# A change to a kernel

A Trainium2 kernel in raw Bass. Each change is traced through the code before it is run; then its result is given, and at the end why.

## The inputs

From the reference program:

~~~python
kernel_name = 'mk_seq_preln_d1_jaxref_r8_3dfc24'
~~~

The reference program's inputs, by name, type and shape:

~~~text
L0_attn_x: float32 [4, 1024, 256]
L0_attn_Wq: float32 [256, 256]
L0_attn_Wk: float32 [256, 256]
L0_attn_Wv: float32 [256, 256]
L0_attn_Wo: float32 [256, 256]
L0_attn_Wb: float32 [256, 16]
L0_ffn_gate_w: float32 [8, 256]
L0_ffn_w_gate: float32 [8, 256, 176]
L0_ffn_w_up: float32 [8, 256, 176]
L0_ffn_w_down: float32 [8, 176, 256]
L0_ffn_sw_gate: float32 [256, 704]
L0_ffn_sw_up: float32 [256, 704]
L0_ffn_sw_down: float32 [704, 256]
L0_ffn_shared_gate_w: float32 [256, 1]
~~~

## The kernel

This version passes the check below. Parts that the changes do not touch are left out, as marked.

~~~python
from contextlib import ExitStack
import concourse.bass as bass
import numpy as np
from concourse import mybir
from concourse.alu_op_type import AluOpType as ALU
F32 = mybir.dt.float32
BF16 = mybir.dt.bfloat16
ACT = mybir.ActivationFunctionType
AX = mybir.AxisListType.X
P = 128
NB, N, D, H, HD = 4, 1024, 256, 16, 16
CT = 32
NC = N // CT
SUB = 16
NQ = N // P
NG = H // 4
E, I, IS = 8, 176, 704
IT = E * I + IS
NI = -(-IT // P)
LAST = IT - P * (NI - 1)
GP = 4
TG = 512
NTG = NB * N // TG
HALF = D // 2
TERMS = 6
QROWS = TERMS * HD
SROWS = QROWS + 3
NEG = -1.0e30
Q_PARTS = (0, 0, 1, 1, 2, 0)
K_PARTS = (0, 1, 0, 1, 0, 2)
class Memory:
    pass
def flat(ap):
    return ap.rearrange("p a b -> p (a b)")
def bc(ap, axis, n):
    shape = list(ap.shape)
    shape.insert(axis, n)
    return ap.unsqueeze(axis).broadcast_to(shape)
def hold(engine, semaphore, value, held):
    engine.wait_ge(semaphore, value)
    engine.sem_inc(held, 1)
# ... lines 42 to 52 left out
        def _(sp):
            for k in range(4):
                for b in range(NB):
                    sp.dma_start(m.x[32 * b:32 * b + 32, 8 * k:8 * k + 8, :],
                                 m.x_in[b].rearrange("(c i) d -> i c d", i=CT)[:, 8 * k:8 * k + 8, :]) \
                        .then_inc(m.x_loaded[k], 16)
        @block.scalar
        def _(act):
            for dst, src in loads:
                act.dma_start(dst, src).then_inc(m.const_loaded, 16)
            act.wait_ge(m.ln_ready, NC + 2)
            nc.scalar.activation(m.rstd[:], m.rstd[:], ACT.Sqrt).then_inc(m.ln_sqrt, 1)
# ... lines 65 to 82 left out
def projections(nc, m):
    bank = m.bank
# ... lines 85 to 188 left out
        def _(act):
            act.wait_ge(m.k_ss, 5)
            nc.scalar.activation(m.rn[:], m.rn[:], ACT.Sqrt).then_inc(m.k_sqrt, 1)
            nc.scalar.activation(m.beta[:], m.beta[:], ACT.Exp, scale=-1.0).then_inc(m.k_sqrt, 1)
        @block.gpsimd
        def _(pool):
            pool.wait_ge(m.k_beta, 3)
            for j in range(4):
                pool.wait_ge(m.k_norm, j + 1)
                for c in range(8 * j, 8 * j + 8):
                    last = nc.gpsimd.tensor_tensor(
                        m.sq[:, c, :].rearrange("p (h e) -> p h e", h=H), k_all[:, c],
                        bc(m.beta[:, c, :], 2, HD), ALU.mult)
                last.then_inc(m.k_kb, 1)
        @block.sync
        def _(sp):
            sp.wait_ge(m.k_q, 1)
            sp.dma_start(m.q_dram, m.q[:]).then_inc(m.k_stored, 16)
            for j in range(4):
                sp.wait_ge(m.k_kb, j + 1)
                sp.dma_start(m.kb_dram[:, 8 * j:8 * j + 8, :], m.sq[:, 8 * j:8 * j + 8, :]).then_inc(m.k_stored, 16)
            sp.wait_ge(m.k_stored, 16 * 5)
def triangular_inverses(nc, m):
    bank = m.bank
    solve_steps = 2 + 4 * (SUB - 1)
    with nc.Block() as block:
        @block.gpsimd
        def _(pool):
            with pool.Fori(0, NC // 2 // GP) as gg:
                for i in range(2 * GP):
                    c = gg * (2 * GP) + i
                    hold(pool, m.g_kt, c + 1, m.held_pool)
                    nc.gpsimd.tensor_copy(m.kc[:], m.kv[:, bass.ds(c, 1), 0, :].rearrange("p a d -> p (a d)")) \
                        .then_inc(m.g_kc, 1)
                hold(pool, m.x_back, gg * GP + GP + 1, m.held_pool)
                nc.gpsimd.tensor_copy(m.xt[:, bass.ds(gg * GP, GP), :], m.xb[:]).then_inc(m.x_copy, 1)
# ... lines 225 to 243 left out
        def _(act):
            with act.Fori(0, NC // 2) as g:
                for u in range(2):
# ... lines 247 to 257 left out
                    for k in range(2):
                        src = m.psum[:, 4:8, 64 * k:64 * k + 64].rearrange("p j (s t) -> p j s t", s=2)
                        dst = m.gs[:].rearrange("p (t u k j s) -> p u k j s t", t=32, u=2, k=2, j=4)[:, u, k]
                        nc.scalar.copy(dst, src).then_inc(m.g_out, 1)
        @block.vector
        def _(dve):
            xl = m.xl[:].rearrange("p g (i k) -> p g i k", i=32)
            gram = m.gram[:].rearrange("p (j i) -> p i j", j=32)
            with dve.Fori(0, NC // 2 // GP) as gg:
                n = 0
                base = gg * solve_steps
# ... lines 269 to 303 left out
def recurrence(nc, m):
    bank = m.bank
# ... lines 306 to 318 left out
    def steps(pe, c, u, more):
# ... lines 320 to 322 left out
        parts = [range(0, 6), range(6, 11), range(11, 16)]
# ... lines 324 to 351 left out
    with nc.Block() as block:
# ... lines 353 to 417 left out
        def _(dve):
            nc.vector.memset(m.s[:], 0.0).then_inc(m.r_s, 1)
            with dve.Fori(0, NC // 2) as g:
                for u in range(2):
                    c = g * 2 + u
                    dve.wait_ge(m.r_wu, 4 * c + 4)
                    for s in range(2):
                        dve.wait_ge(m.r_ws, 2 * c + s + 1)
                        dve.wait_ge(m.r_vo, 2 * c + s + 1)
                        split = "p (k j e) -> p k j e"
                        nc.vector.tensor_tensor(
                            m.vn[:, s].rearrange(split, k=2, j=4), m.wu[:, u, 1].rearrange(split, k=2, j=4),
                            m.psum[:, 4:8, 0:64].rearrange("p j (k e) -> p k j e", k=2),
                            ALU.subtract).then_inc(m.r_vn, 1)
                        dve.wait_ge(m.r_ds, 2 * c + s + 3)
                        nc.vector.tensor_tensor(
                            m.ds[:], m.psum[:, 4:8, 64:128].rearrange("p b (k e) -> p b k e", k=2),
                            bc(bc(m.pairmask[:, 0:32], 1, 2), 1, NB), ALU.mult).then_inc(m.r_dsm, 1)
                        dve.wait_ge(m.r_dsm, 2 * c + s + 1)
                        nc.vector.tensor_tensor(m.s[:], m.s[:], m.ds[:], ALU.add).then_inc(m.r_s, 1)
        @block.sync
        def _(sp):
# ... lines 440 to 726 stand in the diff
        @block.sync
        def _(sp):
            loads = [
                (m.gt[:], m.router_w.rearrange("(k p) e -> p k e", p=P)),
                (m.sel32[:], m.c_sel), (m.key[:], m.c_key),
# ... lines 732 to 734 left out
            for k in range(2):
                for dst, src in ((m.wg, m.w_gate), (m.wu_ffn, m.w_up)):
                    loads.append((dst[:, k, 0:E * I].rearrange("p (e i) -> p e i", e=E),
# ... lines 738 to 743 left out
            for i, (dst, src) in enumerate(loads):
                sp.dma_start(dst, src).then_inc(m.f_gate if i == 0 else m.f_const, 16)
            with sp.Fori(0, NTG // 2) as ss:
                for u in range(2):
                    sp.wait_ge(m.f_xn, ss * 2 + u + 1)
                    sp.dma_start(m.xg[:, u], m.x1_dram[:, bass.ds(ss * 8 + 4 * u, 4), :]).then_inc(m.f_x[u], 16)
# ... lines 750 to 811 left out
        def _(pool):
            with pool.Fori(0, NTG // 2) as ss:
                for u in range(2):
                    s = ss * 2 + u
                    pool.wait_ge(m.f_te, s * 2 + 3)
                    nc.gpsimd.tensor_copy(m.xt2[:, :, bass.ds(s * TG, TG)], m.xs[:, u]).then_inc(m.f_copy, 1)
def router(nc, m):
    NT = NB * NQ
    le, ex, gate = m.lg[:, :, 0:E], m.ex[:], m.lg[:, :, E]
    with nc.Block() as block:
        @block.gpsimd
        def _(pool):
            nc.gpsimd.tensor_copy(m.sel[:], m.sel32[:])
        @block.vector
        def _(dve):
            n = 0
            def step(instruction):
# ... lines 829 to 865 left out
        def _(act):
            act.wait_ge(m.t_dve, 2)
            nc.scalar.activation(ex, ex, ACT.Exp).then_inc(m.t_exp, 1)
            nc.scalar.activation(gate, gate, ACT.Exp, scale=-1.0).then_inc(m.t_exp, 1)
        @block.tensor
        def _(pe):
            pe.wait_ge(m.t_dve, 5 + 8 + 5 + 5 + 5)
            for t in range(NT):
                last = nc.tensor.transpose(m.bank16(t // 8)[0:3 * (E + 1), P * (t % 8):P * (t % 8) + P],
                                           m.cparts[:, t].rearrange("p r e -> p (r e)"), m.ident16[:])
                if t % 8 == 7:
                    last.then_inc(m.t_turn, 1)
def experts(nc, m):
    bank = m.bank
    def before(s, n):
        return s * NI + n - 1 if n >= 2 else s * NI
    with nc.Block() as block:
        @block.sync
        def _(sp):
            with sp.Fori(0, NTG) as s:
                sp.wait_ge(m.e_st, s * 16 + 1)
                sp.dma_start(m.xg[:, 0], m.x1_dram[:, bass.ds(s * 4, 4), :]).then_inc(m.e_x, 16)
                sp.wait_ge(m.e_y, s * 2 + 3)
                sp.dma_start(m.out_seq[:, bass.ds(s * 4, 4), :], m.xg[:, 0]).then_inc(m.e_st, 16)
            sp.wait_ge(m.e_st, 16 * NTG + 1)
        @block.tensor
        def _(pe):
            def up(s, n):
                pe.wait_ge(m.e_h, before(s, n) + 1)
                f = slice(P * n, P * n + P)
                tokens = bass.ds(s * TG, TG)
# ... lines 897 to 918 left out
        def _(act):
            with act.Fori(0, NTG) as s:
                for n in range(NI):
                    act.wait_ge(m.e_g, s * NI + n + 1)
                    act.wait_ge(m.e_h, before(s, n) + 1)
                    nc.scalar.activation(m.sg[:, n % 2, :], bank(3 * (n % 2))[:], ACT.Silu).then_inc(m.e_s, 1)
        @block.vector
        def _(dve):
            with dve.Fori(0, NTG) as s:
                for n in range(NI):
                    dve.wait_ge(m.e_s, s * NI + n + 1)
                    nc.vector.tensor_tensor(m.sg[:, n % 2, :], m.sg[:, n % 2, :], bank(3 * (n % 2) + 1)[:],
                                            ALU.mult).then_inc(m.e_t, 1)
                    dve.wait_ge(m.e_t, s * NI + n + 1)
                    dve.wait_ge(m.e_d, before(s, n) + 1)
                    nc.vector.tensor_tensor(m.h[:, n % 2, :], m.sg[:, n % 2, :], bank(3 * (n % 2) + 2)[:],
                                            ALU.mult).then_inc(m.e_h, 1)
                dve.wait_ge(m.e_d, s * NI + NI + 1)
                dve.wait_ge(m.e_x, s * 16 + 16)
                for i in range(2):
                    x = flat(m.xg[:, 0, 2 * i:2 * i + 2, :])
                    nc.vector.tensor_tensor(x, bank(6 + i)[:], x, ALU.add).then_inc(m.e_y, 1)
def layer(nc, ins, consts, out):
    m = Memory()
    (m.x_in, m.Wq, m.Wk, m.Wv, m.wo_dram, m.Wb, m.w_gate, m.w_up, m.w_down, m.sw_gate, m.sw_up, m.sw_down,
     m.router_w) = ins
    (m.c_cos, m.c_sin, m.c_ident, m.c_rowmask, m.c_pairmask, m.c_masks, m.c_sel, m.c_key) = consts
    m.x_seq = m.x_in.rearrange("b (t p) d -> p (b t) d", p=P)
    m.out_seq = out.rearrange("b (t p) d -> p (b t) d", p=P)
    m.wo_dram = m.wo_dram.rearrange("(k p) n -> p k n", p=P)
    def dram(name, shape, dt=F32):
        return nc.dram_tensor(name, shape, dt, kind="Internal").ap()
    m.q_dram = dram("q_dram", [P, NC, D])
# ... lines 952 to 958 stand in the diff
        m.const_loaded, m.const_done, m.ln_ready, m.ln_sqrt, m.ln_done, m.bn_done = sems("const_loaded const_done ln_ready ln_sqrt ln_done bn_done")
        m.p_xn, m.p_xt, m.p_xte, m.p_qk, m.p_rot, m.p_rope, m.p_v = sems("p_xn p_xt p_xte p_qk p_rot p_rope p_v")
        m.k_q, m.k_sq, m.k_ss, m.k_sqrt, m.k_beta, m.k_lane, m.k_norm = sems("k_q k_sq k_ss k_sqrt k_beta k_lane k_norm")
        m.k_kb, m.k_stored = sems("k_kb k_stored")
        m.g_kc, m.g_kt, m.g_kt1, m.g_kt2, m.g_mm, m.g_out, m.g_tr = sems("g_kc g_kt g_kt1 g_kt2 g_mm g_out g_tr")
# ... lines 964 to 971 stand in the diff
        m.o_mm, m.o_bn = sems("o_mm o_bn")
        m.f_gate, m.f_pad, m.f_const, m.f_xn, m.f_copy, m.f_ln, m.f_sqrt = sems("f_gate f_pad f_const f_xn f_copy f_ln f_sqrt")
        m.f_t, m.f_lg, m.f_lge, m.f_te = sems("f_t f_lg f_lge f_te")
        m.t_dve, m.t_exp, m.t_turn, m.t_out = sems("t_dve t_exp t_turn t_out")
        m.e_st, m.e_x, m.e_y, m.e_h, m.e_g, m.e_d, m.e_t = sems("e_st e_x e_y e_h e_g e_d e_t")
        m.e_s, = sems("e_s")
# ... lines 978 to 985 stand in the diff
        m.a_loaded = sems("a_loaded0 a_loaded1 a_loaded2")
        m.f_x = sems("f_x0 f_x1")
        m.psum = whole.enter_context(nc.psum_tensor("psum", [P, 8, 512], F32))[:]
        m.bank = lambda i: m.psum[:, i, :]
        m.bank16 = lambda i: m.psum[:, i, :].bitcast(BF16)
        def sb(stack, name, shape, dt=F32):
            return stack.enter_context(nc.sbuf_tensor(name, shape, dt))[:]
        m.ident = sb(whole, "ident", [P, P])
        m.ident16 = sb(whole, "ident16", [P, P], BF16)
# ... lines 995 to 997 left out
        m.stats2 = sb(whole, "stats2", [P, NC, 6])
        with ExitStack() as first:
# ... lines 1000 to 1021 left out
            with ExitStack() as stack:
# ... lines 1023 to 1035 left out
                with ExitStack() as inner:
# ... lines 1037 to 1043 left out
                    m.s = sb(inner, "s", [P, NB, 2, 32])
                    m.ds = sb(inner, "ds", [P, NB, 2, 32])
                    m.v = m.q
                    recurrence(nc, m)
        with ExitStack() as stack:
# ... lines 1049 to 1075 stand in the diff
            m.wg = sb(stack, "wg", [P, 2, NI * P])
            m.wu_ffn = sb(stack, "wu_ffn", [P, 2, NI * P])
            m.wd = sb(stack, "wd", [P, NI, D])
            m.gt = sb(stack, "gt", [P, 2, E + 1])
            m.sel32 = sb(stack, "sel32", [3 * (E + 1), NI, P])
# ... lines 1081 to 1100 left out
def constants():
# ... lines 1102 to 1105 left out
    pair = np.zeros((P, 34), np.float32)
    pair[:, 0:32] = (p[:, None] % 32 // HD) == (np.arange(32)[None, :] // HD)
    pair[:, 32], pair[:, 33] = p % 32 < HD, p % 32 >= HD
    unit = np.arange(NI * P)
# ... lines 1110 to 1142 left out
~~~

## The check

Each version is built for the chip and then run in the instruction-level simulator with its race detector on. The run must end, and the outputs must be finite and agree with the reference within bounds. A version can fail by a data race, a semaphore race, a deadlock, NaN or inf, wrong values, a read of memory that it has not written, or a refusal by the build. The simulator fills memory that was never written with NaN and refuses most reads of bytes that still belong to an earlier tile.

## Change 1, to the kernel above

~~~diff
--- before.py
+++ after.py
@@ -440,287 +440,328 @@
             sp.wait_ge(m.r_v, NC + 1)
             sp.dma_start(m.v_dram, m.v[:]).then_inc(m.r_stored, 16)
             sp.wait_ge(m.r_stored, 16)
-def split_and_stack(wait, engine, stack, x, rest, parts, done, base):
+def split_and_stack(pool, held, stack, x, rest, parts, done, base):
     term = [[t for t in range(TERMS) if parts[t] == k] for k in range(3)]
     n = 0
     for k in range(3):
-        out = stack[:, :, term[k][0], :]
+        out = stack[:, :, :, term[k][0], :]
         source = x if k == 0 else rest
         if n:
-            wait(done, base + n)
-        engine.tensor_copy(out, source).then_inc(done, 1)
+            hold(pool, done, base + n, held)
+        pool.tensor_copy(out, source).then_inc(done, 1)
         n += 1
-        wait(done, base + n)
+        hold(pool, done, base + n, held)
         if k < 2:
-            engine.tensor_tensor(rest, source, out, ALU.subtract).then_inc(done, 1)
+            pool.tensor_tensor(rest, source, out, ALU.subtract).then_inc(done, 1)
             n += 1
         for t in term[k][1:]:
-            engine.tensor_copy(stack[:, :, t, :], out).then_inc(done, 1)
+            pool.tensor_copy(stack[:, :, :, t, :], out).then_inc(done, 1)
             n += 1
     return n
 STACK_STEPS = 3 + 2 + 3
-def attention_operands(nc, m, seq):
-    bank16 = m.bank16
+FILLS = 8
+MAX_TILES = [(j, t) for i in range(NQ // 2) for j in range(4) for t in (NQ - 1 - i, i)]
+PIECES = [(j, t, a, min(a + 512, P * t + P)) for j, t in MAX_TILES for a in range(0, P * t + P, 512)]
+NP = len(PIECES)
+STEPS = 4 * NQ
+MAX_STEPS = STEPS - 8
+PARTS_STEP = MAX_STEPS + 2
+FILL_STEPS = [MAX_STEPS, MAX_STEPS + 1] + [PARTS_STEP + 1 + i for i in range(FILLS - 2)]
+FILL_BANKS = (6, 7, 7, 6, 7, 6, 7, 6)
+MAX_OPS = 6
+def attention(nc, m):
+    bank, bank16 = m.bank, m.bank16
+    def everywhere(engine, iteration):
+        iteration(-1, NG - 2, False, True)
+        iteration(-1, NG - 1, True, True)
+        with engine.Fori(0, NB - 1) as seq:
+            for g in range(NG):
+                iteration(seq, g, True, True)
+        for g in range(NG):
+            iteration(NB - 1, g, g < NG - 1, g < NG - 2)
+    def scores(n):
+        return flat(m.psum[:, 2 * (n % 2):2 * (n % 2) + 2, :])
+    sums = flat(m.psum[:, 4:6, :])
     with nc.Block() as block:
         @block.sync
         def _(sp):
-            for i, (dst, src) in enumerate(((m.kn, m.kb_dram), (m.qn, m.q_dram), (m.vn2, m.v_dram))):
-                for cc in range(4):
-                    rows = src.rearrange("(b i) (t c) d -> c b i t d", b=NB, c=4)[cc, bass.ds(seq, 1)]
-                    sp.dma_start(dst[32 * cc:32 * cc + 32], rows.rearrange("b i t d -> (b i) t d")) \
-                        .then_inc(m.a_loaded[i], 16)
-            hold(sp, m.a_loaded[2], seq * 64 + 64, m.held_sp)
+            def load(buffers, seq):
+                for i in buffers:
+                    dst, src = ((m.kn, m.kb_dram), (m.qn, m.q_dram), (m.vn2, m.v_dram))[i]
+                    for cc in range(4):
+                        rows = src.rearrange("(b i) (t c) d -> c b i t d", b=NB, c=4)[cc, bass.ds(seq, 1)]
+                        sp.dma_start(dst[32 * cc:32 * cc + 32], rows.rearrange("b i t d -> (b i) t d")) \
+                            .then_inc(m.a_loaded[i], 16)
+            def iteration(seq, g, maxima, operands):
+                unit = seq * NG + g
+                if g == NG - 2 and operands and not isinstance(seq, int):
+                    sp.wait_ge(m.a_q, (unit + 2) * STACK_STEPS)
+                    sp.wait_ge(m.a_k, (unit + 2) * STACK_STEPS)
+                    load((1, 0), seq + 1)
+                    sp.wait_ge(m.v_vg, unit + 2)
+                    load((2,), seq + 1)
+                if g == 0:
+                    sp.dma_start(m.xres[:], m.x_seq[:, bass.ds(seq * NQ, NQ), :]).then_inc(m.o_x, 16)
+                if maxima:
+                    sp.wait_ge(m.m_rows, unit + 2)
+                    sp.dma_start(m.max_dram, m.mrows[:]).then_inc(m.m_out, 16)
+                    sp.wait_ge(m.m_out, unit * 16 + 32)
+                    h = 4 * ((g + 1) % NG)
+                    sp.dma_start(m.qs[QROWS:SROWS, h:h + 4, :], m.max_dram.rearrange("(r h) t -> r h t", r=3)) \
+                        .then_inc(m.m_in, 16)
+                    hold(sp, m.m_in, unit * 16 + 32, m.held_sp)
+                if g == NG - 1 and not (isinstance(seq, int) and seq < 0):
+                    for t in range(NQ):
+                        sp.wait_ge(m.o_x1, seq * NQ + t + 2)
+                        sp.dma_start(m.x1_dram[:, bass.ds(seq * NQ + t, 1), :], m.xres[:, t:t + 1, :]) \
+                            .then_inc(m.o_st, 16)
+                    hold(sp, m.o_st, seq * (16 * NQ) + 16 * NQ, m.held_sp)
+            load((1, 0, 2), 0)
+            sp.dma_start(m.wo[:], m.wo_dram).then_inc(m.a_const, 16)
+            sp.dma_start(m.masks[:], m.c_masks).then_inc(m.a_const, 16)
+            everywhere(sp, iteration)
+        @block.gpsimd
+        def _(pool):
+            def iteration(seq, g, maxima, operands):
+                unit = seq * NG + g
+                if maxima:
+                    if g == NG - 1:
+                        hold(pool, m.a_loaded[2], seq * 64 + 128, m.held_pool)
+                    if not isinstance(seq, int) or seq >= 0:
+                        hold(pool, m.v_o, unit * NQ + 2, m.held_pool)
+                    h = 4 * ((g + 1) % NG)
+                    nc.gpsimd.tensor_copy(
+                        m.vg[:, (g + 1) % 2, :, :, 0:HD],
+                        m.vn2[:, :, HD * h:HD * h + 64].rearrange("p t (j e) -> p t j e", j=4)).then_inc(m.v_vg, 1)
+                if operands:
+                    if not isinstance(seq, int) or seq >= 0:
+                        hold(pool, m.a_t, unit * FILLS + FILLS, m.held_pool)
+                    h = 4 * ((g + 2) % NG)
+                    for i, stage, source, parts, done in ((1, m.stage_q, m.qn, Q_PARTS, m.a_q),
+                                                          (0, m.stage_k, m.kn, K_PARTS, m.a_k)):
+                        if g == NG - 2:
+                            hold(pool, m.a_loaded[i], seq * 64 + 128, m.held_pool)
+                        split_and_stack(nc.gpsimd, m.held_pool, stage[:, g % 2],
+                                        source[:, :, HD * h:HD * h + 64].rearrange("p t (j e) -> p t j e", j=4),
+                                        m.rest[:], parts, done, (unit + 2) * STACK_STEPS)
+            nc.gpsimd.memset(m.vg[:], 0.0).then_inc(m.a_vg, 1)
+            pool.wait_ge(m.a_vg, 1)
+            nc.gpsimd.memset(m.vg[:, :, :, :, HD:HD + 1], 1.0).then_inc(m.a_vg, 1)
+            everywhere(pool, iteration)
+        @block.tensor
+        def _(pe):
+            def iteration(seq, g, maxima, operands):
+                unit = seq * NG + g
+                now, after, later = 4 * g, 4 * ((g + 1) % NG), 4 * ((g + 2) % NG)
+                first = isinstance(seq, int) and seq < 0
+                def score(kt, j):
+                    pe.wait_ge(m.v_exp, unit * STEPS + 4 * kt + j + 1)
+                    if kt == 0 and j == 0:
+                        pe.wait_ge(m.m_in, unit * 16 + 16)
+                    out = scores(j)
+                    k = m.ks[0:SROWS, now + j, P * kt:P * kt + P]
+                    cuts = [P * kt, 512, N] if kt < 4 else [P * kt, N]
+                    for a, z in zip(cuts, cuts[1:]):
+                        last = nc.tensor.matmul(out[:, a:z], k, m.qs[0:SROWS, now + j, a:z],
+                                                start=True, stop=a != P * kt)
+                        if a == P * kt:
+                            last = nc.tensor.matmul(out[:, a:a + P], m.ident16[:], m.mask_kq[:],
+                                                    start=False, stop=True)
+                    last.then_inc(m.v_s, 1)
+                def values(kt, piece):
+                    a, z = max(512 * piece, P * kt), 512 * piece + 512
+                    if a >= z:
+                        return
+                    pe.wait_ge(m.v_exp, unit * STEPS + 4 * kt + 6)
+                    if kt == 0:
+                        pe.wait_ge(m.v_read, unit + 1)
+                        pe.wait_ge(m.v_vg, unit + 1)
+                        if g == 0:
+                            pe.wait_ge(m.o_x1, seq * NQ + 1)
+                    for j in range(4):
+                        last = nc.tensor.matmul(sums[32 * j:32 * j + 32, a:z], m.vg[:, g % 2, kt, j, :],
+                                                m.p[:, 4 * (kt % 2) + j, a:z], start=kt == 0,
+                                                stop=kt == 4 * piece + 3)
+                    if piece == 1:
+                        last.then_inc(m.v_o, 1)
+                def maximum(i):
+                    j, t, a, z = PIECES[i]
+                    if i < 2:
+                        pe.wait_ge(m.a_e, unit * FILLS + 2 * FILLS)
+                    else:
+                        pe.wait_ge(m.m_max, (unit + 1) * NP + i - 1)
+                    out = bank(6 + i % 2)[:, 0:z - a]
+                    diagonal = z == P * t + P
+                    last = nc.tensor.matmul(out, m.qs[0:QROWS, after + j, P * t:P * t + P],
+                                            m.ks[0:QROWS, after + j, a:z], start=True, stop=not diagonal)
+                    if diagonal:
+                        last = nc.tensor.matmul(out[:, z - a - P:z - a], m.ident16[:], m.mask_qk[:],
+                                                start=False, stop=True)
+                    last.then_inc(m.m_s, 1)
+                def maxima_parts():
+                    pe.wait_ge(m.m_part, (unit + 2) * MAX_OPS)
+                    if operands:
+                        pe.wait_ge(m.a_e, (unit + 2) * FILLS + 1)
+                    for t in range(NQ):
+                        last = nc.tensor.transpose(bank16(6)[0:12, P * t:P * t + P],
+                                                   m.mparts[:, t].rearrange("p r h -> p (r h)"), m.ident16[:])
+                    last.then_inc(m.m_t, 1)
+                def fill(n):
+                    staged, stage = ((m.a_q, m.stage_q), (m.a_k, m.stage_k))[n // 4]
+                    if n % 4 == 0:
+                        pe.wait_ge(staged, (unit + 3) * STACK_STEPS)
+                    done = (unit + 2) * FILLS
+                    if n < 2:
+                        if maxima:
+                            pe.wait_ge(m.m_max, (unit + 1) * NP + NP - 1 + n)
+                    elif n == 3 and maxima:
+                        pe.wait_ge(m.m_rows, unit + 2)
+                    else:
+                        pe.wait_ge(m.a_e, done + (n if n == 2 else n - 1 if n > 3 else 1))
+                    for j in range(4):
+                        for i in range(2):
+                            last = nc.tensor.transpose(
+                                bank16(FILL_BANKS[n])[0:QROWS, P * (2 * j + i):P * (2 * j + i + 1)],
+                                stage[:, g % 2, 2 * (n % 4) + i, j].rearrange("p r e -> p (r e)"), m.ident16[:])
+                    last.then_inc(m.a_t, 1)
+                tiles = 0
+                for kt in range(NQ + 1):
+                    for j in range(4):
+                        step = 4 * kt + j
+                        if kt < NQ and not first:
+                            score(kt, j)
+                        if maxima:
+                            while tiles < min(NP, -(-NP * (step + 1) // MAX_STEPS)):
+                                maximum(tiles)
+                                tiles += 1
+                            if step == PARTS_STEP:
+                                maxima_parts()
+                        if operands and step in FILL_STEPS:
+                            fill(FILL_STEPS.index(step))
+                        if kt > 0 and j in (1, 2) and not first:
+                            values(kt - 1, j - 1)
+                if g == NG - 1 and not first:
+                    output(seq)
+            def output(seq):
+                def turn(t):
+                    if t >= 2:
+                        pe.wait_ge(m.o_n, seq * (2 * NQ) + 2 * t - 2)
+                    for g in range(NG):
+                        last = nc.tensor.transpose(bank(t % 2)[:, P * g:P * g + P], m.ot[:, g, P * t:P * t + P],
+                                                   m.ident[:])
+                    last.then_inc(m.o_t, 1)
+                pe.wait_ge(m.v_read, seq * NG + NG + 1)
+                turn(0)
+                for t in range(NQ):
+                    if t + 1 < NQ:
+                        turn(t + 1)
+                    pe.wait_ge(m.o_n, seq * (2 * NQ) + 2 * t + 2)
+                    if t >= 2:
+                        pe.wait_ge(m.o_te, seq * NQ + t - 1)
+                    for k in range(2):
+                        last = nc.tensor.transpose(bank(2 + t % 2)[:, P * k:P * k + P],
+                                                   m.on[:, t % 2, P * k:P * k + P], m.ident[:])
+                    last.then_inc(m.o_tt, 1)
+                    pe.wait_ge(m.o_te, seq * NQ + t + 1)
+                    if t >= 2:
+                        pe.wait_ge(m.o_x1, seq * NQ + t)
+                    for k in range(2):
+                        last = nc.tensor.matmul(bank(4 + t % 2)[:, 0:D], m.ont[:, t % 2, k, :], m.wo[:, k, :],
+                                                start=k == 0, stop=k == 1)
+                    last.then_inc(m.o_mm, 1)
+            pe.wait_ge(m.a_masks, 3)
+            pe.wait_ge(m.a_vg, 2)
+            everywhere(pe, iteration)
+        @block.scalar
+        def _(act):
+            def iteration(seq, g, maxima, operands):
+                unit = seq * NG + g
+                first = isinstance(seq, int) and seq < 0
+                h = 4 * ((g + 2) % NG)
+                for step in range(STEPS + 1):
+                    kt, j = divmod(step, 4)
+                    if step < STEPS and not first:
+                        act.wait_ge(m.v_s, unit * STEPS + step + 1)
+                        if j == 0:
+                            act.wait_ge(m.v_o, unit * NQ + kt + 1)
+                        nc.scalar.activation(m.p[:, 4 * (kt % 2) + j, P * kt:N], scores(j)[:, P * kt:N],
+                                             ACT.Exp).then_inc(m.v_exp, 1)
+                    if operands and step in FILL_STEPS:
+                        n = FILL_STEPS.index(step)
+                        act.wait_ge(m.a_t, (unit + 2) * FILLS + n + 1)
+                        dst = (m.qs, m.ks)[n // 4]
+                        tokens = slice(2 * P * (n % 4), 2 * P * (n % 4) + 2 * P)
+                        nc.scalar.copy(dst[0:QROWS, h:h + 4, tokens],
+                                       bank16(FILL_BANKS[n])[0:QROWS, :].rearrange("p (h t) -> p h t", h=4)) \
+                            .then_inc(m.a_e, 1)
+                if g == NG - 1 and not first:
+                    for t in range(NQ):
+                        act.wait_ge(m.o_tt, seq * NQ + t + 1)
+                        if t >= 2:
+                            act.wait_ge(m.o_mm, seq * NQ + t - 1)
+                        nc.scalar.copy(flat(m.ont[:, t % 2]), bank(2 + t % 2)[:, 0:D]).then_inc(m.o_te, 1)
+            everywhere(act, iteration)
         @block.vector
         def _(dve):
-            dve.wait_ge(m.a_loaded[0], seq * 64 + 64)
-            split_and_stack(dve.wait_ge, nc.vector, m.stage_k[:].rearrange("p t h r e -> p (t h) r e"),
-                            m.kn[:].rearrange("p t (h e) -> p (t h) e", h=H),
-                            m.rest_k[:].rearrange("p (t e) -> p t e", e=HD), K_PARTS, m.a_k, seq * STACK_STEPS)
-            for n in range(2 * NQ):
-                t, hh = divmod(n, 2)
-                dve.wait_ge(m.a_kt, seq * 16 + n + 1)
-                nc.vector.tensor_copy(m.ks[0:QROWS, 8 * hh:8 * hh + 8, P * t:P * t + P],
-                                      bank16(4 + n % 4)[0:QROWS, :].rearrange("p (h t) -> p h t", h=8)) \
-                    .then_inc(m.a_ke, 1)
-        @block.gpsimd
-        def _(pool):
-            hold(pool, m.a_loaded[1], seq * 64 + 64, m.held_pool)
-            split_and_stack(lambda a, b: hold(pool, a, b, m.held_pool), nc.gpsimd, m.stage_q[:].rearrange("p t h r e -> p (t h) r e"),
-                            m.qn[:].rearrange("p t (h e) -> p (t h) e", h=H),
-                            m.rest_q[:].rearrange("p (t e) -> p t e", e=HD), Q_PARTS, m.a_q, seq * STACK_STEPS)
-        @block.scalar
-        def _(act):
-            for n in range(2 * NQ):
-                t, hh = divmod(n, 2)
-                act.wait_ge(m.a_qt, seq * 16 + n + 1)
-                nc.scalar.copy(m.qs[0:QROWS, 8 * hh:8 * hh + 8, P * t:P * t + P],
-                               bank16(n % 4)[0:QROWS, :].rearrange("p (h t) -> p h t", h=8)).then_inc(m.a_qe, 1)
-        @block.tensor
-        def _(pe):
-            for stage, first, staged, turned, read in ((m.stage_k, 4, m.a_k, m.a_kt, m.a_ke),
-                                                       (m.stage_q, 0, m.a_q, m.a_qt, m.a_qe)):
-                pe.wait_ge(staged, (seq + 1) * STACK_STEPS)
-                for n in range(2 * NQ):
-                    t, hh = divmod(n, 2)
-                    if n >= 4:
-                        pe.wait_ge(read, seq * 16 + n - 3)
-                    for h in range(8):
-                        last = nc.tensor.transpose(bank16(first + n % 4)[0:QROWS, P * h:P * h + P],
-                                                   stage[:, t, 8 * hh + h].rearrange("p r e -> p (r e)"), m.ident16[:])
-                    last.then_inc(turned, 1)
-def attention_maxima(nc, m, seq):
-    def pair(n):
-        return flat(m.psum[:, 2 * (n % 4):2 * (n % 4) + 2, :])
-    with nc.Block() as block:
-        @block.tensor
-        def _(pe):
-            with pe.Fori(0, H) as h:
+            def maxima_of(unit):
+                for i, (j, t, a, z) in enumerate(PIECES):
+                    dve.wait_ge(m.m_s, unit * NP + i + 1)
+                    nc.vector.tensor_reduce(m.nmax[:, a // 512, t, j:j + 1], bank(6 + i % 2)[:, 0:z - a], AX, ALU.max,
+                                            negate=True).then_inc(m.m_max, 1)
+                dve.wait_ge(m.m_max, unit * NP + NP)
+                nm = m.nmax[:, 0]
+                nc.vector.tensor_tensor(nm[:, 4:NQ], nm[:, 4:NQ], m.nmax[:, 1, 4:NQ], ALU.min).then_inc(m.m_part, 1)
+                n = 1
+                dve.wait_ge(m.m_part, unit * MAX_OPS + n)
+                for k in range(3):
+                    nc.vector.tensor_copy(m.mparts[:, :, k, :], nm).then_inc(m.m_part, 1)
+                    n += 1
+                    dve.wait_ge(m.m_part, unit * MAX_OPS + n)
+                    if k < 2:
+                        nc.vector.tensor_tensor(nm, nm, m.mparts[:, :, k, :], ALU.subtract).then_inc(m.m_part, 1)
+                        n += 1
+                        dve.wait_ge(m.m_part, unit * MAX_OPS + n)
+                assert n == MAX_OPS
+                dve.wait_ge(m.m_t, unit + 1)
+                if not isinstance(unit, int) or unit > 0:
+                    dve.wait_ge(m.m_out, unit * 16)
+                nc.vector.tensor_copy(m.mrows[:], bank16(6)[0:12, :]).then_inc(m.m_rows, 1)
+            def output(seq):
+                def divide(t):
+                    dve.wait_ge(m.o_t, seq * NQ + t + 1)
+                    o = bank(t % 2).rearrange("p (h e) -> p h e", h=H)
+                    nc.vector.reciprocal(m.rsum[:, t % 2], o[:, :, HD]).then_inc(m.o_n, 1)
+                    dve.wait_ge(m.o_n, seq * (2 * NQ) + 2 * t + 1)
+                    if t >= 2:
+                        dve.wait_ge(m.o_tt, seq * NQ + t - 1)
+                    nc.vector.tensor_tensor(m.on[:, t % 2].rearrange("p (h e) -> p h e", h=H), o[:, :, 0:HD],
+                                            bc(m.rsum[:, t % 2], 2, HD), ALU.mult).then_inc(m.o_n, 1)
+                divide(0)
+                dve.wait_ge(m.o_x, seq * 16 + 16)
                 for t in range(NQ):
-                    pe.wait_ge(m.m_max, seq * (H * NQ) + h * NQ + t + 1)
-                    out = pair(t)
-                    q = m.qs[0:QROWS, bass.ds(h, 1), P * t:P * t + P].rearrange("p a t -> p (a t)")
-                    n = P * t + P
-                    for a in range(0, n, 512):
-                        z = min(a + 512, n)
-                        k = m.ks[0:QROWS, bass.ds(h, 1), a:z].rearrange("p a t -> p (a t)")
-                        nc.tensor.matmul(out[:, a:z], q, k, start=True, stop=z < n)
-                    nc.tensor.matmul(out[:, n - P:n], m.ident16[:], m.mask_qk[:], start=False,
-                                     stop=True).then_inc(m.m_s, 1)
-            pe.wait_ge(m.m_part, seq * 5 + 5)
-            hold(pe, m.m_max, (seq + 1) * (H * NQ) + 4, m.held)
-            for t in range(NQ):
-                last = nc.tensor.transpose(m.bank16(0)[0:3 * H, P * t:P * t + P],
-                                           m.mparts[:, t].rearrange("p r h -> p (r h)"), m.ident16[:])
-            last.then_inc(m.m_t, 1)
-        @block.vector
-        def _(dve):
-            with dve.Fori(0, H) as h:
+                    if t + 1 < NQ:
+                        divide(t + 1)
+                    dve.wait_ge(m.o_mm, seq * NQ + t + 1)
+                    nc.vector.tensor_tensor(m.xres[:, t, :], bank(4 + t % 2)[:, 0:D], m.xres[:, t, :], ALU.add) \
+                        .then_inc(m.o_x1, 1)
                 for t in range(NQ):
-                    dve.wait_ge(m.m_s, seq * (H * NQ) + h * NQ + t + 1)
-                    nc.vector.tensor_reduce(m.nmax[:, t, bass.ds(h, 1)], pair(t)[:, 0:P * t + P], AX, ALU.max,
-                                            negate=True).then_inc(m.m_max, 1)
-            dve.wait_ge(m.m_max, (seq + 1) * (H * NQ) + 4)
-            n = 0
-            for k in range(3):
-                nc.vector.tensor_copy(m.mparts[:, :, k, :], m.nmax[:]).then_inc(m.m_part, 1)
-                n += 1
-                dve.wait_ge(m.m_part, seq * 5 + n)
-                if k < 2:
-                    nc.vector.tensor_tensor(m.nmax[:], m.nmax[:], m.mparts[:, :, k, :], ALU.subtract) \
-                        .then_inc(m.m_part, 1)
-                    n += 1
-                    dve.wait_ge(m.m_part, seq * 5 + n)
-            dve.wait_ge(m.m_t, seq + 1)
-            nc.vector.tensor_copy(m.mrows[:], m.bank16(0)[0:3 * H, :]).then_inc(m.m_rows, 1)
-        @block.sync
-        def _(sp):
-            sp.wait_ge(m.m_rows, seq + 1)
-            sp.dma_start(m.max_dram, m.mrows[:]).then_inc(m.m_out, 16)
-            sp.wait_ge(m.m_out, seq * 16 + 16)
-            sp.dma_start(m.qs[QROWS:SROWS], m.max_dram.rearrange("(r h) t -> r h t", r=3)).then_inc(m.m_in, 16)
-            hold(sp, m.m_in, seq * 16 + 16, m.held_sp)
-def attention_values(nc, m, seq):
-    def scores(n):
-        return flat(m.psum[:, 2 * (n % 2):2 * (n % 2) + 2, :])
-    def sums(u, r, a, z):
-        return flat(m.psum[:, 4 + 2 * u:6 + 2 * u, :])[r, a:z]
-    with nc.Block() as block:
-        @block.gpsimd
-        def _(pool):
-            with pool.Fori(0, 2) as gp:
-                for u in range(2):
-                    g = gp * 2 + u
-                    pool.wait_ge(m.v_read, seq * NG + g + 1)
-                    nc.gpsimd.tensor_copy(
-                        m.vg[:, u, :, :, 0:HD],
-                        m.vn2[:, :, bass.ds(g * 64, 64)].rearrange("p t (j e) -> p t j e", j=4)).then_inc(m.v_vg, 1)
-        @block.tensor
-        def _(pe):
-            def score(gp, u, kt, j):
-                g = gp * 2 + u
-                unit = (seq * NG + g) * (4 * NQ) + 4 * kt + j
-                h = g * 4 + j
-                pe.wait_ge(m.v_exp, unit + 1)
-                out = scores(j)
-                k = m.ks[0:SROWS, bass.ds(h, 1), P * kt:P * kt + P].rearrange("p a t -> p (a t)")
-                cuts = [P * kt, 512, N] if kt < 4 else [P * kt, N]
-                for a, z in zip(cuts, cuts[1:]):
-                    q = m.qs[0:SROWS, bass.ds(h, 1), a:z].rearrange("p a t -> p (a t)")
-                    last = nc.tensor.matmul(out[:, a:z], k, q, start=True, stop=a != P * kt)
-                    if a == P * kt:
-                        last = nc.tensor.matmul(out[:, a:a + P], m.ident16[:], m.mask_kq[:], start=False, stop=True)
-                last.then_inc(m.v_s, 1)
-            def values(gp, u, kt, piece):
-                g = gp * 2 + u
-                a, z = max(512 * piece, P * kt), 512 * piece + 512
-                if a >= z:
-                    return
-                pe.wait_ge(m.v_exp, (seq * NG + g) * (4 * NQ) + 4 * kt + 6)
-                if kt == 0:
-                    pe.wait_ge(m.v_read, seq * NG + g + 1)
-                    pe.wait_ge(m.v_vg, seq * NG + g + 1)
-                for j in range(4):
-                    last = nc.tensor.matmul(sums(u, slice(32 * j, 32 * j + 32), a, z), m.vg[:, u, kt, j, :],
-                                            m.p[:, 4 * (kt % 2) + j, a:z], start=kt == 0,
-                                            stop=kt == 4 * piece + 3)
-                if piece == 1:
-                    last.then_inc(m.v_o, 1)
-            with pe.Fori(0, 2) as gp:
-                for u in range(2):
-                    for kt in range(NQ + 1):
-                        for j in range(4):
-                            if kt < NQ:
-                                score(gp, u, kt, j)
-                            if kt > 0 and j in (1, 2):
-                                values(gp, u, kt - 1, j - 1)
-        @block.scalar
-        def _(act):
-            with act.Fori(0, 2) as gp:
-                for u in range(2):
-                    for kt in range(NQ):
-                        for j in range(4):
-                            g = gp * 2 + u
-                            act.wait_ge(m.v_s, (seq * NG + g) * (4 * NQ) + 4 * kt + j + 1)
-                            if j == 0:
-                                act.wait_ge(m.v_o, (seq * NG + g) * NQ + kt + 1)
-                            nc.scalar.activation(m.p[:, 4 * (kt % 2) + j, P * kt:N], scores(j)[:, P * kt:N],
-                                                 ACT.Exp).then_inc(m.v_exp, 1)
-        @block.vector
-        def _(dve):
-            with dve.Fori(0, 2) as gp:
-                for u in range(2):
-                    g = gp * 2 + u
-                    dve.wait_ge(m.v_o, (seq * NG + g) * NQ + NQ + 2)
-                    nc.vector.tensor_copy(m.ot[:, bass.ds(g, 1), :].rearrange("p a t -> p (a t)"),
-                                          sums(u, slice(0, P), 0, N)).then_inc(m.v_read, 1)
-def attention_output(nc, m, seq):
-    bank = m.bank
-    with nc.Block() as block:
-        @block.sync
-        def _(sp):
-            sp.dma_start(m.xres[:], m.x_seq[:, bass.ds(seq * NQ, NQ), :]).then_inc(m.o_x, 16)
-            for t in range(NQ):
-                sp.wait_ge(m.o_x1, seq * NQ + t + 1)
-                sp.dma_start(m.x1_dram[:, bass.ds(seq * NQ + t, 1), :], m.xres[:, t:t + 1, :]).then_inc(m.o_st, 16)
-            hold(sp, m.o_st, seq * (16 * NQ) + 16 * NQ, m.held_sp)
-        @block.tensor
-        def _(pe):
-            def turn(t):
-                if t >= 2:
-                    pe.wait_ge(m.o_n, seq * (2 * NQ) + 2 * t - 2)
-                for g in range(NG):
-                    last = nc.tensor.transpose(bank(t % 2)[:, P * g:P * g + P], m.ot[:, g, P * t:P * t + P], m.ident[:])
-                last.then_inc(m.o_t, 1)
-            turn(0)
-            for t in range(NQ):
-                if t + 1 < NQ:
-                    turn(t + 1)
-                pe.wait_ge(m.o_n, seq * (2 * NQ) + 2 * t + 2)
-                if t >= 2:
-                    pe.wait_ge(m.o_te, seq * NQ + t - 1)
-                for k in range(2):
-                    last = nc.tensor.transpose(bank(2 + t % 2)[:, P * k:P * k + P],
-                                               m.on[:, t % 2, P * k:P * k + P], m.ident[:])
-                last.then_inc(m.o_tt, 1)
-                pe.wait_ge(m.o_te, seq * NQ + t + 1)
-                if t >= 2:
-                    pe.wait_ge(m.o_x1, seq * NQ + t - 1)
-                for k in range(2):
-                    last = nc.tensor.matmul(bank(4 + t % 2)[:, 0:D], m.ont[:, t % 2, k, :], m.wo[:, k, :],
-                                            start=k == 0, stop=k == 1)
-                last.then_inc(m.o_mm, 1)
-        @block.scalar
-        def _(act):
-            for t in range(NQ):
-                act.wait_ge(m.o_tt, seq * NQ + t + 1)
-                if t >= 2:
-                    act.wait_ge(m.o_mm, seq * NQ + t - 1)
-                nc.scalar.copy(flat(m.ont[:, t % 2]), bank(2 + t % 2)[:, 0:D]).then_inc(m.o_te, 1)
-        @block.vector
-        def _(dve):
-            def divide(t):
-                dve.wait_ge(m.o_t, seq * NQ + t + 1)
-                o = bank(t % 2).rearrange("p (h e) -> p h e", h=H)
-                nc.vector.reciprocal(m.rsum[:, t % 2], o[:, :, HD]).then_inc(m.o_n, 1)
-                dve.wait_ge(m.o_n, seq * (2 * NQ) + 2 * t + 1)
-                if t >= 2:
-                    dve.wait_ge(m.o_tt, seq * NQ + t - 1)
-                nc.vector.tensor_tensor(m.on[:, t % 2].rearrange("p (h e) -> p h e", h=H), o[:, :, 0:HD],
-                                        bc(m.rsum[:, t % 2], 2, HD), ALU.mult).then_inc(m.o_n, 1)
-            divide(0)
-            dve.wait_ge(m.o_x, seq * 16 + 16)
-            for t in range(NQ):
-                if t + 1 < NQ:
-                    divide(t + 1)
-                dve.wait_ge(m.o_mm, seq * NQ + t + 1)
-                nc.vector.tensor_tensor(m.xres[:, t, :], bank(4 + t % 2)[:, 0:D], m.xres[:, t, :], ALU.add) \
-                    .then_inc(m.o_x1, 1)
-            for t in range(NQ):
-                dve.wait_ge(m.o_x1, seq * NQ + t + 1)
-                nc.vector.bn_stats(m.stats2[:, bass.ds(seq * NQ + t, 1), :].rearrange("p a f -> p (a f)"),
-                                   m.xres[:, t, :]).then_inc(m.o_bn, 1)
-def attention(nc, m):
-    with nc.Block() as block:
-        @block.sync
-        def _(sp):
-            sp.dma_start(m.wo[:], m.wo_dram).then_inc(m.a_const, 16)
-            sp.dma_start(m.masks[:], m.c_masks).then_inc(m.a_const, 16)
-        @block.gpsimd
-        def _(pool):
-            nc.gpsimd.memset(m.vg[:], 0.0).then_inc(m.a_vg, 1)
-            pool.wait_ge(m.a_vg, 1)
-            nc.gpsimd.memset(m.vg[:, :, :, :, HD:HD + 1], 1.0)
-        @block.vector
-        def _(dve):
-            nc.vector.memset(m.ks[QROWS:SROWS], 1.0)
+                    dve.wait_ge(m.o_x1, seq * NQ + t + 2)
+                    nc.vector.bn_stats(m.stats2[:, bass.ds(seq * NQ + t, 1), :].rearrange("p a f -> p (a f)"),
+                                       m.xres[:, t, :]).then_inc(m.o_bn, 1)
+            def iteration(seq, g, maxima, operands):
+                unit = seq * NG + g
+                if maxima:
+                    maxima_of(unit + 1)
+                if not isinstance(seq, int) or seq >= 0:
+                    dve.wait_ge(m.v_o, unit * NQ + NQ + 2)
+                    nc.vector.tensor_copy(m.ot[:, g, :], sums).then_inc(m.v_read, 1)
+                    if g == NG - 1:
+                        output(seq)
+            nc.vector.memset(m.ks[QROWS:SROWS], 1.0).then_inc(m.a_masks, 1)
             dve.wait_ge(m.a_const, 32)
-            nc.vector.tensor_copy(m.mask_qk[:], m.masks[:, 0, :])
-            nc.vector.tensor_copy(m.mask_kq[:], m.masks[:, 1, :])
-    with nc.Fori(0, NB) as seq:
-        attention_operands(nc, m, seq)
-        attention_maxima(nc, m, seq)
-        attention_values(nc, m, seq)
-        attention_output(nc, m, seq)
+            nc.vector.tensor_copy(m.mask_qk[:], m.masks[:, 0, :]).then_inc(m.a_masks, 1)
+            nc.vector.tensor_copy(m.mask_kq[:], m.masks[:, 1, :]).then_inc(m.a_masks, 1)
+            everywhere(dve, iteration)
 def second_norm(nc, m):
     bank = m.bank
     with nc.Block() as block:
@@ -952,7 +993,7 @@
     m.kb_dram = dram("kb_dram", [P, NC, D])
     m.v_dram = dram("v_dram", [P, NC, D])
     m.x1_dram = dram("x1_dram", [P, NB * NQ, D])
-    m.max_dram = dram("max_dram", [3 * H, N], BF16)
+    m.max_dram = dram("max_dram", [12, N], BF16)
     with ExitStack() as whole:
         def sems(names):
             return [whole.enter_context(nc.semaphore(name)) for name in names.split()]
@@ -964,8 +1005,7 @@
         m.solve, m.x_back, m.x_copy, m.g_an, m.held, m.held_sp, m.held_pool = sems("solve x_back x_copy g_an held held_sp held_pool")
         m.r_xc, m.r_wu_mm, m.r_wu, m.r_wt_mm, m.r_wt, m.r_kb, m.r_ws = sems("r_xc r_wu_mm r_wu r_wt_mm r_wt r_kb r_ws")
         m.r_vn, m.r_ds, m.r_dsm, m.r_s, m.r_vo, m.r_v, m.r_stored = sems("r_vn r_ds r_dsm r_s r_vo r_v r_stored")
-        m.a_const, m.a_vg, m.a_k, m.a_q, m.a_kt, m.a_qt, m.a_ke = sems("a_const a_vg a_k a_q a_kt a_qt a_ke")
-        m.a_qe, = sems("a_qe")
+        m.a_const, m.a_masks, m.a_vg, m.a_k, m.a_q, m.a_t, m.a_e = sems("a_const a_masks a_vg a_k a_q a_t a_e")
         m.m_max, m.m_s, m.m_part, m.m_t, m.m_rows, m.m_out, m.m_in = sems("m_max m_s m_part m_t m_rows m_out m_in")
         m.v_read, m.v_vg, m.v_exp, m.v_s, m.v_o = sems("v_read v_vg v_exp v_s v_o")
         m.o_x, m.o_x1, m.o_st, m.o_n, m.o_t, m.o_te, m.o_tt = sems("o_x o_x1 o_st o_n o_t o_te o_tt")
@@ -978,8 +1018,8 @@
         m.starts = [
             (m.e_d, 1), (m.e_h, 1), (m.e_st, 1), (m.e_y, 1), (m.f_copy, 2), (m.f_lge, 1), (m.f_t, 1),
             (m.f_te, 1), (m.f_xn, 2), (m.g_an, 1), (m.g_kt, 1), (m.g_kt1, 1), (m.g_mm, 1), (m.g_out, 1),
-            (m.g_tr, 1), (m.m_max, 4), (m.p_rope, 2), (m.p_rot, 5), (m.p_v, 1), (m.p_xt, 1), (m.p_xte, 1),
-            (m.r_ds, 2), (m.r_v, 1), (m.r_vo, 2), (m.v_exp, 2), (m.v_o, 2), (m.v_read, 2), (m.x_back, 1),
+            (m.g_tr, 1), (m.o_x1, 1), (m.p_rope, 2), (m.p_rot, 5), (m.p_v, 1), (m.p_xt, 1), (m.p_xte, 1),
+            (m.r_ds, 2), (m.r_v, 1), (m.r_vo, 2), (m.v_exp, 2), (m.v_o, 2), (m.v_read, 1), (m.x_back, 1),
             (m.x_copy, 1),
         ]
         m.x_loaded = sems("x_loaded0 x_loaded1 x_loaded2 x_loaded3")
@@ -1049,27 +1089,25 @@
             m.kn = sb(stack, "kn", [P, NQ, D])
             m.qn = sb(stack, "qn", [P, NQ, D])
             m.vn2 = sb(stack, "vn2", [P, NQ, D])
-            m.rest_k = sb(stack, "rest_k", [P, NQ * D])
-            m.rest_q = sb(stack, "rest_q", [P, NQ * D])
-            m.stage_k = sb(stack, "stage_k", [P, NQ, H, TERMS, HD], BF16)
-            m.stage_q = sb(stack, "stage_q", [P, NQ, H, TERMS, HD], BF16)
+            m.rest = sb(stack, "rest", [P, NQ, 4, HD])
+            m.stage_k = sb(stack, "stage_k", [P, 2, NQ, 4, TERMS, HD], BF16)
+            m.stage_q = sb(stack, "stage_q", [P, 2, NQ, 4, TERMS, HD], BF16)
             m.ks = sb(stack, "ks", [P, H, N], BF16)
             m.qs = sb(stack, "qs", [P, H, N], BF16)
             m.wo = sb(stack, "wo", [P, 2, D])
             m.masks = sb(stack, "masks", [P, 2, P])
             m.mask_qk = sb(stack, "mask_qk", [P, P], BF16)
             m.mask_kq = sb(stack, "mask_kq", [P, P], BF16)
-            m.nmax = sb(stack, "nmax", [P, NQ, H])
-            m.mparts = sb(stack, "mparts", [P, NQ, 3, H], BF16)
-            m.mrows = sb(stack, "mrows", [3 * H, N], BF16)
+            m.nmax = sb(stack, "nmax", [P, 2, NQ, 4])
+            m.mparts = sb(stack, "mparts", [P, NQ, 3, 4], BF16)
+            m.mrows = sb(stack, "mrows", [12, N], BF16)
             m.rsum = sb(stack, "rsum", [P, 2, H])
             m.vg = sb(stack, "vg", [P, 2, NQ, 4, 32])
             m.p = sb(stack, "p", [P, 8, N])
-            m.ot = m.stage_k.rearrange("p t h r e -> p (t h r e)").bitcast(F32)[:, 0:NG * N] \
-                .rearrange("p (g t) -> p g t", g=NG)
-            m.xres = m.kn
-            m.on = m.rest_k[:, 0:2 * D].rearrange("p (u d) -> p u d", u=2)
-            m.ont = m.rest_k[:, 2 * D:4 * D].rearrange("p (u k t) -> p u k t", u=2, k=2)
+            m.ot = sb(stack, "ot", [P, NG, N])
+            m.xres = sb(stack, "xres", [P, NQ, D])
+            m.on = sb(stack, "on", [P, 2, D])
+            m.ont = sb(stack, "ont", [P, 2, 2, P])
             attention(nc, m)
         with ExitStack() as stack:
             m.xt2 = sb(stack, "xt2", [P, 2, NB * N])
~~~

### Trace

1. Hunks in order.
- `split_and_stack` becomes Pool only and works on 4-D views with one `rest`.
- `attention_operands/maxima/values/output` become one block, with per-engine `everywhere` loops over units `seq*NG+g`. It touches banks 0-3 (scores), 4-5 (sums) and 6-7 (maxima, fills), and semaphores a_*, m_*, v_*, o_*.
- `max_dram` shrinks to 12 rows.
- `a_kt`, `a_qt`, `a_ke`, `a_qe` go; `a_masks`, `a_t`, `a_e` come.
- `starts` drops m_max, gains (o_x1, 1), and sets v_read to 1.
- Buffers: `rest`, `stage_*`, `nmax`, `mparts`, `mrows` change shape; `ot`, `xres`, `on`, `ont` become their own tensors.

2. Space per partition. kn, qn, vn2 24576; rest 2048; stages 24576; ks, qs 65536; wo 2048; masks 1024+512; nmax 256; mparts 192; mrows 2048; rsum 128; vg 8192; p 32768; ot 16384; xres 8192; on, ont 4096: total 192576. The old list came to 203648, so the stack shrinks.

3. Staging. Q_PARTS gives terms [0,1,5],[2,3],[4], so copies 3, subtractions 2, extras 3: 8 = STACK_STEPS. K gives [0,2,4],[1,3],[5], also 8. Does the K split overwrite `rest` while Q still reads it? The k=2 copy is followed by `hold(pool, done, base + n, held)`, so that read is complete. Stage slot g%2 is reused two units later: `hold(pool, m.a_t, unit * FILLS + FILLS, ...)`. At unit 0 that is 8, exactly the fills of unit -2. Closed.

4. Reload of kn, qn, vn2. At seq=0, g=2, unit=2, SP waits a_q and a_k >= 32. Units -2..1 give 4*8=32, all four head groups of seq 0. For vn2, `m.v_vg >= unit+2` = 4, from units -1..2. Pool then waits for a_loaded 128. SP's waits need only earlier Pool work, plus this unit's vg copy, which precedes the a_loaded hold. No cycle.

5. Maxima. t<4 has one piece, t>=4 has two: NP=48, and two are issued per step over 24 steps. `maximum(i)` in bank 6+i%2 waits m_max >= 48(unit+1)+i-1, so the reduction of i-2 is done. For i<2 it waits a_e >= 8unit+16: unit -1 needs 8, unit 14 needs 128 = 16 fill iterations (-2..13). `nmax[:,1,0:4]` is never written, but the read is `m.nmax[:, 1, 4:NQ]`. MAX_OPS is 1+3+2=6. Closed.

6. Banks 6 and 7. Fill 0 (bank 6) waits for 47 reductions, fill 1 (bank 7) for 48. `maxima_parts` in bank 6 waits for fill 0's evacuation. Fill 2 waits done+2; fill 3 waits `m.m_rows`, so DVE has left bank 6; fills 4..7 wait done+3..done+6, each the preceding same-bank copy. In unit -2 fill 3 waits done+1. FILL_STEPS end at 32, reached by PE (steps to 35) and ACT (range 33). Closed.

7. Row path. SP at unit -1 waits m_rows 1, then m_out 16, then m_in 16. PE at unit 0 waits m_in 16. DVE rewrites `mrows` after `m_out >= unit*16`. `max_dram` is rewritten only after `hold(sp, m.m_in, ...)`. Closed.

8. Scores and values. v_exp starts at 2, so step s waits for exp s-2; `values(kt-1, ...)` waits for all four exps of kt-1. v_o starts at 2, so p[kt%2] is reused after values kt-2. Middle unit 5, kt=3: v_s is 173 at j=0 and v_o must be 44, which is 42 values passes, through kt=1. vg slot (g+1)%2 is overwritten after `m.v_o >= unit*NQ+2`, so unit-1 is finished. v_read starts at 1, so unit n's first sums follow n copies. Closed.

9. Output banks. `turn` in banks 0 and 1 follows all 32 exps, because values(7) waited v_exp 32unit+34. Projection t=0 in bank 4 waits `m.v_read >= seq*NG+NG+1`; t>=2 waits o_x1 >= 8seq+t, which with the start of 1 is add t-2. The next sequence's first sums wait `o_x1 >= seq*NQ+1`, all earlier adds. PE cannot leave output before o_n and o_te for t=7, so scores may reuse banks 0-3. `ot` is rewritten after v_o counts that PE issues after its transposes, and the Trainium skill says matmuls complete in program order. Closed.

10. `xres`. It is loaded at g==0 by `sp.dma_start(m.xres[:], ...)`, with no wait of its own. What precedes it on SP? At (seq, 3): m_rows, m_out, m_in, then for each t `sp.wait_ge(m.o_x1, seq * NQ + t + 2)`, the stores, and `hold(sp, m.o_st, ...)`. The stores have therefore finished reading. The adds are ordered by o_x1.

11. `xres` has a third user. DVE runs `nc.vector.bn_stats(..., m.xres[:, t, :]).then_inc(m.o_bn, 1)` after all eight adds. For seq=0: the add of t=7 brings o_x1 to 9; DVE then starts bn_stats 0..7; SP in parallel sees o_x1 >= 9, stores row 7, waits o_st 128, goes to (1, 0) and loads all of `xres` for sequence 1. Is there an indirect edge from those bn_stats to SP? The only semaphore they raise is o_bn, and SP waits for it nowhere in this block. The next DVE signal SP waits for is m_rows of unit 4, after the load in SP's order. The m_rows wait of (0, 3) concerns `maxima_of`, which DVE runs before output.

12. Could a loop edge or block end supply the order? The removed `attention_output` closed its block inside `nc.Fori`; the new loop is `engine.Fori` inside a single block. The kernel already gives engines such loops with different trip counts in one block (`pool.Fori(0, NC // 2 // GP)` beside `act.Fori(0, NC // 2)`), so they cannot meet at each back edge. The Trainium skill's overview says engines run in parallel and synchronise only through semaphores. The seq 2 to 3 passage has no back edge at all, and shows the same gap. DMA store time may hide the overlap in practice, but it is not an order. The suspicion stands: bn_stats read against DMA write on `xres`, at seq 0→1, 1→2 and 2→3.

13. Remaining places. `wo` and the masks reach PE through a_const 32, then a_masks 3. `ks[QROWS:SROWS]` is set before PE by the same wait. `on` and `ont` rewrites for t<2 of the next sequence follow o_t and o_tt from later PE work. No deadlock appears: SP sends the m_in that PE needs before waiting for o_x1.

14. Weighing: counts, banks and space hold, and values would probably come out right. The one fault is the missing edge from the bn_stats of one sequence to the `xres` reload of the next, present on every schedule as an unordered pair. The race detector is expected to report it as a data race in SBUF.

Verdict before the run: it fails with a data race (chance of passing: 14 in 100).

### Result

The version failed with a data race.

~~~text
RaceCondition: Single-core race (core 0)
WRITE(xres) without proper synchronization with prior op READ(xres) which is DVE instruction #1090, but this WRITE is only synchronized with DVE instructions through #1089. The current op is SDMA packets on HWDGE queue of SP (qSPDynamicHW) engines 0,1,2,3,4,5,6,7,8,9,10,11,12,13,14,15 (#67 on engine 0).
Prior Instruction I-9503 : DVE BNStats out=[dt.float32@stats2_set:R[DVE_tmp_9508][[192, 128], [1, 6]]] in=[dt.float32@xres_set:[[2048, 128], [1, 256]]]  update:S[o_bn]++1
Current Instruction I-2433 :  SP DMACopy out=[dt.float32@xres_set:[[2048, 128], [256, 8], [1, 256]], R64[SP_bcreg0_lo:SP_bcreg0_hi]] in=[dt.float32@in_L0_attn_x_dram_set:R[SP_tmp_2431][[256, 128], [32768, 8], [1, 256]], R64[SP_bcreg0_lo:SP_bcreg0_hi]] queue=qSPDynamicHW mode=Copy oob_is_err=True cce_op=AluOpType.bypass single_packet=False ant_dge_precooked=True  update:S[o_x]+=16
~~~

## Trying a fix

Step 11 found this fault: the message's prior op, DVE #1090, is a BNStats reading `xres` and raising `o_bn`; the unsynchronised write is the `o_x` load on SP's queue, ordered only through DVE #1089. SP must wait for all eight statistics before that reload.

~~~diff
--- before.py
+++ after.py
@@ -516,4 +516,5 @@
                         sp.dma_start(m.x1_dram[:, bass.ds(seq * NQ + t, 1), :], m.xres[:, t:t + 1, :]) \
                             .then_inc(m.o_st, 16)
+                    sp.wait_ge(m.o_bn, seq * NQ + NQ)
                     hold(sp, m.o_st, seq * (16 * NQ) + 16 * NQ, m.held_sp)
             load((1, 0, 2), 0)
~~~

Each sequence raises `o_bn` eight times, so `seq * NQ + NQ` is 8, 16, 24, 32 and covers exactly the reads before the next load. The following `o_bn` increments need `o_x`, which that load raises, so none can come before the wait. DVE needs nothing further from SP to finish, so no cycle arises. No buffer or semaphore is added. The remaining risk is a second fault hidden behind this one, or left-out handling of `o_bn`. Chance of passing: 84 in 100.

The patched version passed the check.

The run confirms that the pair on `xres` is ordered, and the check found no second fault behind it; the patched version was not run on a chip. The patch cures the fault. It gives up the overlap of the `xres` reload with the `bn_stats`, which is the fault itself; at the last sequence, where no reload follows in this block, the wait orders nothing that `xres` needs.

## Why change 1 failed

The rule comes from the Trainium skill's architecture page: engines synchronise only through semaphores, and unsynced concurrent access to the same memory is a real hazard. Before the change the `bn_stats` also had no waiter on SP, but `attention_output` closed its own block before the next sequence's loads. A chip could compute statistics from the next sequence's rows (not run).

The trace in hindsight. The verdict before the run was right. Step 11 decided it: it followed `o_x1` to 9, `o_st` to 128 and the reload at (1, 0), and found `o_bn` without a waiter on SP.

Recounted and holding: 192576 and 203648 bytes, NP = 48, the fill waits, v_s 173 and v_o 44 in unit 5.

Step 12 partly inferred from trip counts that the engine loops have no common back edge. The result settles that no such edge orders this pair; the 2 to 3 passage was not separately reported.

To carry over. When per-sequence blocks are merged into one block with per-engine loops, list every reader of each buffer that a DMA reloads, and check that each reader's completion is ordered before the reload; for a reader on another engine, by a semaphore that the issuing engine waits for directly or through a chain of waits. A wait for the last writer and the stores does not cover another engine's later read.
